# A change to a kernel

A Trainium2 kernel in raw Bass. Each change is traced through the code before it is run; then its result is given, and at the end why.

## The inputs

The reference program's inputs, by name, type and shape:

~~~text
x: float32 [4, 128, 512]
ctx_1024: float32 [4, 2048, 512]
_lenS2: int32 [4]
L0_xattn_Wq: float32 [512, 1024]
L0_xattn_Wk: float32 [512, 1024]
L0_xattn_Wv: float32 [512, 1024]
L0_xattn_Wo: float32 [1024, 512]
L0_xattn_q_norm_w: float32 [64]
L0_xattn_k_norm_w: float32 [64]
L0_attn_w_qkv: float32 [512, 3, 16, 64]
L0_attn_b_qkv: float32 [3, 16, 64]
L0_attn_w_out: float32 [16, 64, 512]
L0_attn_b_out: float32 [512]
L0_ffn_w_gate: float32 [1536, 512]
L0_ffn_w_up: float32 [1536, 512]
L0_ffn_w_down: float32 [512, 1536]
~~~

## The kernel

This version passes the check below. Parts that the changes do not touch are left out, as marked.

~~~python
from contextlib import ExitStack
import concourse.bass as bass
from concourse import mybir
F32 = mybir.dt.float32
F32R = mybir.dt.float32r
F16 = mybir.dt.float16
BF16 = mybir.dt.bfloat16
I32 = mybir.dt.int32
ALU = mybir.AluOpType
ACT = mybir.ActivationFunctionType
AX_X = mybir.AxisListType.X
ABSMAX = bass.bass_isa.ReduceOp.absmax
P = 128
B = 4
D = 512
KD = D // P
S = 2048
HEADS, HD = 16, 64
E = HEADS * HD
HH = 8
HALVES = HEADS // HH
CHUNK = 512
TILES = CHUNK // P
CHUNKS = S // CHUNK
UNITS = HALVES * B
GROUPS = HEADS // 2
PROJS = B * GROUPS * CHUNKS
PARTS = 2 * PROJS
SCORE_LAG, EXP_LAG, PV_LAG = 7, 15, 18
PV_LATER = PARTS - 12
CTX_RAWS, KTS, VS, PROBS, PTS, QS = 4, 3, 10, 10, 4, 3
PIECES = 3 * 12
WGROUP = 4
W_FIRST, W_EVERY, W_BATCH = 2, 3, PIECES // B
SIDE_COLS = (0, 2, 1, 3, 4, 5)
DRAINED = 8 + 4 * len(SIDE_COLS)
SIDES = DRAINED + 8
S_FIRST, S_EVERY, S_BATCH = 5, 4, 14
X_AT = (-1, 11, 15, 19)
Q_LOAD, Q_LOAD_KEPT = 5, 1
BQK_AT = 52
MASKS_AT = SCORE_LAG
FREE_AT = 120
X0_AT = (2, 4, 5)
Q_AT = {2: (0, 0), 18: (1, 0), 22: (2, 0), 26: (3, 0), 31: (0, 1), 35: (1, 1), 39: (2, 1), 43: (3, 1)}
Q_UNITS = list(Q_AT.values())
OUT_FIRST, NORM_AT, WO_FIRST = (257, 261, 265), (260, 264), 249
LAST_SCORES = {257: 125, 258: 126, 260: 127}
MIN_SCALE = 1e-12
QMAX = 32767.0
ROUND = 1.5 * 2.0 ** 23
VW = HD + 1
FF = 1536
KF = FF // P
BLOCK = 32
LN_EPS = 1e-5
RMS_EPS = 1e-5
C_UP, W_UP = 256.0, 8192.0
CW = 1.0 / (C_UP * W_UP)
Q_UP, K_UP, V_UP, P_UP = 32.0, 1024.0, 16.0, 4096.0
W2_UP = 16.0
PE_TURNS = PARTS - 16
WARM_DRAIN, WARM_PRODUCT = 2, 3
LN_P_UP = 8.317766166719343
S_SCALE = 1.0 / (Q_UP * K_UP * 8.0)
NEG = -1e30
LOWEST = -3e38
def wait(eng, semaphore, value):
    if not isinstance(value, int) or value > 0:
        eng.wait_ge(semaphore, value)
def program(nc, x, ctx_t, lens, wq, wk, wv, wo, q_norm, k_norm, w_qkv, b_qkv, w_out, b_out,
            w_gate, w_up, w_down, out):
    with ExitStack() as whole:
        held = {}
        def sb(name, shape, dt, ctx=whole):
            return ctx.enter_context(nc.sbuf_tensor(name, shape, dt))
        def sems(ctx, names, early=False):
            handles = [nc.alloc_semaphore(n) for n in names.split()]
            held.setdefault((id(ctx), early), []).extend(handles)
            return handles
        def give_back(ctx, early=False):
            nc.clear_and_free_semaphores(held.pop((id(ctx), early)))
        def give_all_back():
            nc.clear_and_free_semaphores([h for handles in held.values() for h in handles])
            nc.all_engine_barrier()
        whole.callback(give_all_back)
        pair = [whole.enter_context(nc.psum_tensor(f"pair{i}", [P, 4, 256], F32)) for i in range(2)]
        bank = [pair[i // 2][:, 2 * (i % 2):2 * (i % 2) + 2, :].rearrange("p a n -> p (a n)") for i in range(4)]
        bank += [whole.enter_context(nc.psum_tensor(f"bank{i}", [P, 512], F32)) for i in range(4, 8)]
        resid = sb("resid", [P, B, D], F32)
        q_kept = nc.dram_tensor("q_kept", [B, HALVES, P, 2, HH // 2, P], F16, kind="Internal").ap()
        w_kept = nc.dram_tensor("w_kept", [PIECES, P, 2 * D], F16, kind="Internal").ap()
        ident = sb("ident", [P, P], F32)
        ident16 = sb("ident16", [P, P], F16)
        half_neg = sb("half_neg", [P, 64], F32)
        side_kept = nc.dram_tensor("side_kept", [SIDES, P, 2 * D], F16, kind="Internal").ap()
        x_tops, bqk = sb("x_tops", [P, B], F32), sb("bqk", [P, HEADS], F32)
        x_scale, x_inv = sb("x_scale", [P, 1], F32), sb("x_inv", [P, 1], F32)
        raws = sb("raws", [P, CTX_RAWS * D], F32)
        ctx_raw = [raws[:, i * D:(i + 1) * D].rearrange("p (k s) -> p k s", k=KD) for i in range(CTX_RAWS)]
        xt = raws[:, :].bitcast(F16).rearrange("p (a k s) -> p a k s", a=2, k=KD)
# ... lines 102 to 127 left out
def project(nc, to, x_hi, x_lo, w_hi, w_lo, between=None):
    n = len(x_hi)
    for k in range(n):
        if between:
            between(k)
        nc.tensor.matmul(to, x_hi[k], w_hi[k], start=(k == 0), stop=False)
        nc.tensor.matmul(to, x_hi[k], w_lo[k], start=False, stop=False)
        mm = nc.tensor.matmul(to, x_lo[k], w_hi[k], start=False, stop=(k == n - 1))
    return mm
def cross_attention(nc, sems, sb, bank, g):
    with g["stages"][0] as c:
# ... lines 139 to 166 left out
        k_n = sb("k_n", [P, TILES, 2, HD], F32, c)
        k_lh = [sb(f"k_lh{i}", [P, 2, CHUNK], F16, c) for i in range(2)]
        kt = [sb(f"kt{i}", [P, 2 * TILES, P], F16, c) for i in range(KTS)]
        v_both = [sb(f"v_both{i}", [P, TILES, 2, 2, VW], F16, c) for i in range(VS)]
        v_hi, v_lo = ([v[:, :, :, part, :] for v in v_both] for part in range(2))
# ... lines 172 to 183 left out
        NB = D // BLOCK
# ... lines 185 to 217 left out
        item_hi_done, item_lo_done, proj_done = sems(c, "item_hi_done item_lo_done proj_done")
        k_sq_done, k_ms_done, k_rinv_done, k_n_done, k_hi_done, k_lo_done = sems(
            c, "k_sq_done k_ms_done k_rinv_done k_n_done k_hi_done k_lo_done")
        kt_in = sems(c, "kt_in0 kt_in1")
        pt_in = sems(c, " ".join(f"pt_in{i}" for i in range(PTS)))
        v_hi_done, v_lo_done = sems(c, "v_hi_done v_lo_done")
        s_done, s_max_done, head_max_done, neg_max_done = sems(c, "s_done s_max_done head_max_done neg_max_done")
        p_done, p_hi_done, p_lo_done, pv_done, sum_done, o_done = sems(c, "p_done p_hi_done p_lo_done pv_done o_sum_done o_done")
        pair, scores, q_bank = g["pair"], bank[4:6], bank[6]
# ... lines 227 to 229 left out
        def k_of(d):
            return pair[d % 2][:, :, 0:2 * HD].rearrange("p t (h e) -> p t h e", h=2)
        def v_of(d):
            return pair[d % 2][:, :, 2 * HD:4 * HD].rearrange("p t (h e) -> p t h e", h=2)
        def part(lag, slot):
            n = slot - lag
            return n if 0 <= n < PARTS else None
        ITEMS = {-1: [("w", 0, 0), ("w", 1, 0)] + [("c", 0, t) for t in range(4)]}
# ... lines 238 to 252 left out
        def raw_of(j):
            return probs[j][:, :].rearrange("p (k s) -> p k s", k=KD) if j < PROBS else ctx_raw[(j - PROBS) % CTX_RAWS]
        def raw_in(j):
            n, i = divmod(j - PROBS, CTX_RAWS)
            return (first_in[j], 16) if j < PROBS else (ctx_in[i], 16 * (n + 1))
        def split(slot):
            return ITEMS.get(slot, [])
        def item_rows(item):
            kind, i, j = item
            if kind == "c":
                return g["ctx_t"][i * CHUNKS + j // TILES, j % TILES]
            if kind == "w":
                return g[("wk", "wv")[i]].rearrange("(k p) n -> p k n", p=P)[:, :, 2 * HD * j:2 * HD * (j + 1)]
            return g["wq"].rearrange("(k p) n -> p k n", p=P)[:, :, D * i + P * j:D * i + P * (j + 1)]
        def item_at(part, item):
            kind, i, j = item
            if kind == "c":
                return (ctx_hi, ctx_lo)[part][:, j, :, :]
            if kind == "w":
                return (wkv_hi, wkv_lo)[part][:, :, j, 2 * HD * i:2 * HD * (i + 1)]
            return wq_at[part][:, :, P * j:P * (j + 1)]
        def q_unit(lag, slot):
            return Q_UNITS.index(Q_AT[slot - lag]) if slot - lag in Q_AT else None
        def x_batch(lag, slot):
            return X_AT.index(slot - lag) if slot - lag in X_AT else None
        def masked_chunk(slot):
            b, at = divmod(slot - MASKS_AT, 2 * CHUNKS * GROUPS)
            return (b, at // 2) if 0 <= b < B and at % 2 == 0 and at < 2 * CHUNKS else None
        def pair_of_scores(slot):
            if slot == SCORE_LAG + 1:
                return 0
            if slot > PARTS:
                return LAST_SCORES.get(slot)
            d, odd = divmod(slot - SCORE_LAG, 2)
            return d if 0 < d < PROJS and not odd else None
        def scores_read(slot):
            if slot == SCORE_LAG + 2:
                return [0, 1]
            if slot - 1 in LAST_SCORES:
                return [2 * LAST_SCORES[slot - 1], 2 * LAST_SCORES[slot - 1] + 1]
            n = slot - SCORE_LAG - 1
            return [n] if 2 <= n < 2 * min(LAST_SCORES.values()) else []
        def head_of(n):
            return 2 * (n // 8) + n % 2
        LAST = PARTS + PV_LAG
        def value_slot(n):
            return n + PV_LAG + (n < PV_LATER)
        def values_at(slot):
            return [n for n in (slot - PV_LAG - 1, slot - PV_LAG) if 0 <= n < PARTS and value_slot(n) == slot]
        def whole_unit(lag, slot):
            ends = [n for n in values_at(slot - lag) if n % 8 == 7 and n < PARTS - 1]
            return ends[0] // 8 if ends else None
        def batch_at(lag, slot):
            return NORM_AT.index(slot - lag) if slot - lag in NORM_AT else None
        def side(lag, slot):
            b, at = divmod(slot - lag, 2 * CHUNKS * GROUPS)
            j, at = divmod(at - S_FIRST, S_EVERY)
            return S_BATCH * (b - 1) + j if at == 0 and 0 <= j < S_BATCH and 1 <= b < B and S_BATCH * (b - 1) + j < SIDES else None
        def side_rows(j):
            if j < GROUPS:
                return g["wo"][j * P:(j + 1) * P, :]
            if j >= DRAINED:
                return g["w_out"][(j - DRAINED) * P:(j - DRAINED + 1) * P, :]
            n, k = SIDE_COLS[(j - GROUPS) // KD], (j - GROUPS) % KD
            return g["w_qkv"][k * P:(k + 1) * P, n * D:(n + 1) * D]
        def side_home(j):
            if j < GROUPS:
                return wo_at[:, :, j, :]
            n, k = SIDE_COLS[(j - GROUPS) // KD], (j - GROUPS) % KD
            return w_qkv_at[:, :, k, n * D:(n + 1) * D]
        def weight(lag, slot):
            b, at = divmod(slot - lag, 2 * CHUNKS * GROUPS)
            j, at = divmod(at - 2 * W_FIRST - (6 if b == 0 else 0), 2 * W_EVERY)
            return W_BATCH * b + j if at == 0 and 0 <= j < W_BATCH and 0 <= b < B else None
        def weight_rows(j):
            i, k = divmod(j, KF)
            if i < 2:
                return (g["w_gate"], g["w_up"])[i][k * P:(k + 1) * P, :]
            return g["w_down"][k // (KF // KD) * P:(k // (KF // KD) + 1) * P, k % (KF // KD) * D:(k % (KF // KD) + 1) * D]
        def q_unit_loaded(slot):
            u, at = divmod(slot - Q_LOAD_KEPT, 8)
            if at == 0 and 0 < u < B * GROUPS and u != GROUPS // 2:
                return u
            return GROUPS // 2 if slot == 8 * (GROUPS // 2) + Q_LOAD else None
        @block.sync
        def _(sp):
            def load(j):
                if j >= PROBS + CTX_RAWS:
                    sp.wait_ge(item_lo_done, j - CTX_RAWS + 1)
                sp.dma_start(raw_of(j), item_rows(item_list[j])).then_inc(raw_in(j)[0], 16)
            for j in range(PROBS + CTX_RAWS):
                load(j)
                if j == 2:
                    sp.dma_start(resid[:, 0, :], g["x"][0]).then_inc(x_in[0], 16)
            for i, n in enumerate(("q_norm", "k_norm")):
                sp.dma_start(qk_norm[:, i, :], g[n].partition_broadcast(P)).then_inc(norm_in, 16)
            sp.dma_start(lens_i[:, :], g["lens"].partition_broadcast(P)).then_inc(lens_in, 16)
            for slot in range(-1, LAST):
                if (b := x_batch(-4, slot)) is not None and b:
                    sp.dma_start(resid[:, b, :], g["x"][b]).then_inc(x_in[b], 16)
                if slot == BQK_AT:
                    for t in range(2):
                        sp.dma_start(bqk[:, :].rearrange("p (i t) -> p i t", t=2)[:, :, t],
                                     g["b_qkv"][t * E:(t + 1) * E].rearrange("(i p) -> p i", p=P),
                                     allow_slow_non_contiguous=True).then_inc(bqk_in[0], 16)
                if (n := part(EXP_LAG + 1, slot)) is not None and n < PE_TURNS:
                    sp.wait_ge(p_lo_done, n + 1)
                    wait(sp, pv_done, n - PTS + 1)
                    sp.dma_start_transpose(pt[n % PTS][:, :, :],
                                           p_parts[n % PTS][:, :, :].rearrange("p a k -> p (a k)")).then_inc(pt_in[n % PTS], 16)
                d = slot // 2 - 2
                if slot % 2 == 0 and 0 <= d < PROJS:
                    sp.wait_ge(k_lo_done, d + 1)
                    if d >= KTS:
                        sp.wait_ge(s_done, d - KTS + 1)
                    sp.dma_start_transpose(kt[d % KTS][:, :, :],
                                           k_lh[d % 2][:, :, :].rearrange("p a n -> p (a n)")).then_inc(kt_in[d % 2], 16)
                for item in split(slot):
                    if PROBS + CTX_RAWS <= no[item] + CTX_RAWS < len(item_list):
                        load(no[item] + CTX_RAWS)
                if (b := x_batch(5 if slot > 5 else 0, slot)) is not None:
                    sp.wait_ge(xl0_done, b + 1)
                    for i in range(2):
                        sp.dma_start_transpose(xt0[i][:, :, b * P:(b + 1) * P], x_parts[:, i, :]).then_inc(xt0_in[b], 16)
                if (m := q_unit(5, slot)) is not None:
                    if m == 1:
                        sp.wait_ge(s_done, CHUNKS)
                    if m == 5:
                        sp.wait_ge(q_in[GROUPS // 2 % QS], 16 * (GROUPS // 2 // QS + 1))
                    sp.wait_ge(q_lo_done, m + 1)
                    wait(sp, q_out, 16 * m)
                    sp.dma_start_transpose(q_turned.rearrange("p a h q -> p (a h) q"),
                                           q_stack[:, :, :, :].rearrange("p a h e -> p (a h e)")).then_inc(q_turned_in, 16)
                if (m := q_unit(7, slot)) is not None:
                    sp.wait_ge(q_turned_in, 16 * (m + 1))
                    sp.dma_start(g["q_kept"][Q_UNITS[m][0], Q_UNITS[m][1]], q_turned).then_inc(q_out, 16)
                u = q_unit_loaded(slot)
                if u is not None:
                    wait(sp, s_done, CHUNKS * (u - QS + 1))
                    b, group = u // GROUPS, u % GROUPS
                    if u == GROUPS // 2:
                        sp.wait_ge(q_turned_in, 16 * (Q_UNITS.index((0, 1)) + 1))
                        sp.dma_start(q_st[u % QS][:, :, :], q_turned[:, :, 0, :]).then_inc(q_in[u % QS], 16)
                    else:
                        sp.wait_ge(q_out, 16 * (Q_UNITS.index((b, group // 4)) + 1))
                        sp.dma_start(q_st[u % QS][:, :, :], g["q_kept"][b, group // 4][:, :, group % 4, :]
                                     ).then_inc(q_in[u % QS], 16)
                if (j := weight(10, slot)) is not None:
                    sp.wait_ge(w_lo_done, j + 1)
                    wait(sp, w_kept_done[j % 2], 16 * (j // 2))
                    sp.dma_start_transpose(w_turned[j % 2][:, :, :],
                                           w_parts[j % 2][:, :, :].rearrange("p a n -> p (a n)")).then_inc(w_turned_in[j % 2], 16)
                if (u := whole_unit(4, slot)) is not None:
                    sp.wait_ge(ol_done, u + 1)
                    sp.dma_start_transpose(ot[:, u // GROUPS, :, u % GROUPS, :],
                                           o_parts[u % 2][:, :, :].rearrange("p a n -> p (a n)")).then_inc(ot_in[u % 2], 16)
                if (b := batch_at(4, slot)) is not None:
                    sp.wait_ge(item_lo_done, len(item_list))
                    sp.wait_ge(xl_done, b + 1)
                    sp.dma_start_transpose(xt[:, :, :, b * P:(b + 1) * P].rearrange("p a k s -> p (a k) s"),
                                           xn_parts[b % 2][:, :, :].rearrange("p a n -> p (a n)")).then_inc(xt_in[b], 16)
                if 0 <= (j := slot - WO_FIRST) < GROUPS:
                    if j == 0:
                        for i in range(2):
                            sp.wait_ge(side_kept_done[i], 16 * SIDES // 2)
                    sp.wait_ge(proj_done, PARTS - GROUPS + 1 + j)
                    sp.dma_start(side_home(j), side_kept[j].rearrange("p (a n) -> p a n", a=2)).then_inc(side_in[j // 4], 16)
                if slot == PARTS:
                    sp.wait_ge(proj_done, PARTS)
                for j in range(GROUPS + 3 * (slot - PARTS - 2), GROUPS + 3 * (slot - PARTS - 1)):
                    if GROUPS <= j < DRAINED:
# ... lines 424 to 427 left out
        def _(pool):
# ... lines 429 to 431 left out
            def x_root(b):
                pool.wait_ge(agg0, b + 1)
                nc.gpsimd.tensor_scalar(var_eps0[:, b:b + 1], mean_var0[:, b, 1:2], LN_EPS, None, ALU.add).then_inc(v_eps0, 1)
                pool.wait_ge(v_eps0, b + 1)
                nc.gpsimd.tensor_tensor(rstd0[:, b:b + 1], var_eps0[:, b:b + 1], half_neg[:, 0:1], ALU.pow).then_inc(rs0, 1)
            def x_low(b):
                pool.wait_ge(xh0_done, b + 1)
                nc.gpsimd.tensor_tensor(x_parts[:, 1, :], x_rows[:, :], x_parts[:, 0, :], ALU.subtract).then_inc(xl0_done, 1)
            def keys_low(d):
                pool.wait_ge(k_hi_done, d + 1)
                nc.gpsimd.tensor_tensor(k_lh[d % 2][:, 1, :], k_n[:, :, :, :].rearrange("p t h e -> p (t h e)"),
                                        k_lh[d % 2][:, 0, :], ALU.subtract).then_inc(k_lo_done, 1)
            nc.gpsimd.iota(key_no[:, :], [[1, CHUNK]], base=0, channel_multiplier=0,
                           allow_small_or_imprecise_dtypes=True).then_inc(ready, 1)
# ... lines 446 to 456 left out
            for slot in range(LAST):
# ... lines 458 to 464 left out
                d = slot // 2 - 1
                if slot > PARTS and slot % 2 == 0 and d - 1 < PROJS:
                    keys_low(d - 1)
                if (n := part(EXP_LAG + 1, slot)) is not None:
# ... lines 469 to 471 left out
                if slot <= PARTS and slot % 2 == 0 and 0 <= d - 1:
                    keys_low(d - 1)
                if slot % 2 == 0 and 0 <= d < PROJS:
                    pool.wait_ge(k_ms_done, d + 1)
                    wait(pool, k_n_done, d - 1)
                    nc.gpsimd.tensor_tensor(k_rinv[d % 2][:, :], k_ms[d % 2][:, :], half_neg[:, 0:2 * TILES],
                                            ALU.pow).then_inc(k_rinv_done, 1)
                if (m := q_unit(2, slot)) is not None:
                    pool.wait_ge(q_ms_done, m + 1)
                    if m == 0:
                        pool.wait_ge(norm_done, 1)
                    nc.gpsimd.tensor_tensor(q_rinv[m % 2][:, :], q_ms[m % 2][:, :], half_neg[:, 0:HH], ALU.pow).then_inc(q_rinv_done, 1)
                    pool.wait_ge(q_rinv_done, m + 1)
                    nc.gpsimd.tensor_tensor(q_sq, q_rinv[m % 2][:, :].unsqueeze(2).to_broadcast([P, HH, HD]),
                                            norm_w[:, :].unsqueeze(1).to_broadcast([P, HH, HD]), ALU.mult).then_inc(q_rw_done, 1)
                if (b := x_batch(1, slot)) is not None and b:
                    x_root(b)
                if (b := x_batch(4, slot)) is not None and b:
                    x_low(b)
                if (j := weight(3, slot)) is not None:
                    pool.wait_ge(w_inv_done, j + 1)
                    pool.wait_ge(w_up_done, j + 1)
                    nc.gpsimd.tensor_tensor(w_raw[j % 2][:, :, :], w_raw[j % 2][:, :, :],
                                            w_inv[:, :].unsqueeze(2).to_broadcast([P, NB, BLOCK]), ALU.mult).then_inc(w_div_done, 1)
                if (j := weight(5, slot)) is not None:
                    pool.wait_ge(w_int_done, j + 1)
                    nc.gpsimd.tensor_tensor(w_raw[j % 2][:, :, :], w_raw[j % 2][:, :, :],
                                            w_up[j % 2][:, :].unsqueeze(2).to_broadcast([P, NB, BLOCK]), ALU.mult).then_inc(w_deq_done, 1)
                if (u := whole_unit(3, slot)) is not None:
                    pool.wait_ge(oh_done, u + 1)
                    nc.gpsimd.tensor_tensor(o_parts[u % 2][:, 1, :], o_n[u % 2][:, :, :].rearrange("p h e -> p (h e)"),
                                            o_parts[u % 2][:, 0, :], ALU.subtract).then_inc(ol_done, 1)
                if (b := batch_at(1, slot)) is not None:
                    pool.wait_ge(agg, b + 1)
                    nc.gpsimd.tensor_scalar(var_eps[:, b:b + 1], mean_var[:, b, 1:2], LN_EPS, None, ALU.add).then_inc(v_eps, 1)
                    pool.wait_ge(v_eps, b + 1)
                    nc.gpsimd.tensor_tensor(rstd[:, b:b + 1], var_eps[:, b:b + 1], half_neg[:, 0:1], ALU.pow).then_inc(rs, 1)
                if (b := batch_at(4, slot)) is not None:
                    pool.wait_ge(xh_done, b + 1)
                    nc.gpsimd.tensor_tensor(xn_parts[b % 2][:, 1, :], xn[b % 2], xn_parts[b % 2][:, 0, :],
                                            ALU.subtract).then_inc(xl_done, 1)
        @block.scalar
        def _(act):
            def item_high(item):
                n, (kind, i, j) = no[item], item
                act.wait_ge(*raw_in(n))
                if kind == "c" and i:
                    act.wait_ge(proj_done, 2 * CHUNKS * (GROUPS * i - 1) + j // 2 + 1)
                if kind == "w" and j >= 6:
                    act.wait_ge(qp_done, 2 * B)
                if kind == "q" and i:
                    act.wait_ge(qp_done, B)
                nc.scalar.activation(item_at(0, item), raw_of(n), ACT.Copy,
                                     scale=C_UP if kind == "c" else W_UP).then_inc(item_hi_done, 1)
            def x_high(b):
                act.wait_ge(x0_done, b + 1)
                if b:
                    act.wait_ge(xt0_in[b - 1], 32)
                nc.scalar.activation(x_parts[:, 0, :], x_rows[:, :], ACT.Copy).then_inc(xh0_done, 1)
            for slot in range(-1, LAST):
                d = slot // 2 - 1
                if slot % 2 == 0 and 0 <= d < PROJS:
                    act.wait_ge(proj_done, 2 * d + 2)
                    if d == 0:
                        act.wait_ge(consts, 2)
                    wait(act, k_ms_done, d)
                    nc.scalar.activation(k_sq[:, :, :, 0:HD], k_of(d), ACT.Square, scale=1.0 / (8.0 * K_UP)).then_inc(k_sq_done, 1)
                    if d == 0:
                        act.wait_ge(ready, 1 + 2 * VS)
                    if d >= VS:
                        act.wait_ge(pv_done, 2 * (d - VS) + 2)
                    nc.scalar.activation(v_hi[d % VS][:, :, :, 0:HD], v_of(d), ACT.Copy,
                                         scale=V_UP * CW).then_inc(v_hi_done, 1)
                if (n := part(EXP_LAG, slot)) is not None:
                    act.wait_ge(neg_max_done, head_of(n) + 1)
                    nc.scalar.activation(probs[n % PROBS][:, :], probs[n % PROBS][:, :], ACT.Exp, scale=S_SCALE,
                                         bias=neg_max[head_of(n) % 4][:, 0:1]).then_inc(p_done, 1)
                for i, item in enumerate(split(slot)):
                    item_high(item)
                    if slot == -1 and i == X0_AT[2]:
                        x_high(0)
                if (b := x_batch(3, slot)) is not None and b:
                    x_high(b)
                if (m := q_unit(1, slot)) is not None:
                    act.wait_ge(qp_done, m + 1)
                    wait(act, q_w_done, m)
                    nc.scalar.activation(q_sq, q_bank[:, :].rearrange("p (h e) -> p h e", h=HH), ACT.Square,
                                         scale=1.0 / W_UP).then_inc(q_sq_done, 1)
                if (m := q_unit(4, slot)) is not None:
                    act.wait_ge(q_w_done, m + 1)
                    wait(act, q_turned_in, 16 * m)
                    nc.scalar.activation(q_stack[:, 0, :, :], q_raw, ACT.Copy).then_inc(q_hi_done, 1)
                if (n := part(EXP_LAG, slot)) is not None:
                    act.wait_ge(p_done, n + 1)
                    if n - PTS < PE_TURNS:
                        wait(act, pt_in[n % PTS], 16 * (n // PTS))
                    else:
                        act.wait_ge(pt_turned, n - PTS - PE_TURNS + 1)
                    nc.scalar.activation(p_parts[n % PTS][:, 0, :], probs[n % PROBS][:, :], ACT.Copy).then_inc(p_hi_done, 1)
                if slot % 2 == 1 and 0 <= d < PROJS:
                    act.wait_ge(k_n_done, d + 1)
                    wait(act, kt_in[d % 2], 16 * (d // 2))
                    nc.scalar.activation(k_lh[d % 2][:, 0, :], k_n[:, :, :, :].rearrange("p t h e -> p (t h e)"),
                                         ACT.Copy).then_inc(k_hi_done, 1)
                if (j := weight(7, slot)) is not None:
                    act.wait_ge(w_deq_done, j + 1)
                    wait(act, w_turned_in[j % 2], 16 * (j // 2))
                    nc.scalar.activation(w_parts[j % 2][:, 0, :], w_raw[j % 2][:, :, :].rearrange("p a i -> p (a i)"),
                                         ACT.Copy).then_inc(w_hi_done, 1)
                if (j := weight(0, slot)) is not None:
                    wait(act, w_lo_done, j - 1)
                    nc.scalar.dma_start(w_raw[j % 2][:, :, :].rearrange("p a i -> p (a i)"), weight_rows(j)).then_inc(w_in[j % 2], 16)
                if (j := weight(13, slot)) is not None:
                    act.wait_ge(w_turned_in[j % 2], 16 * (j // 2 + 1))
                    nc.scalar.dma_start(g["w_kept"][j], w_turned[j % 2][:, :, :].rearrange("p a i -> p (a i)")).then_inc(w_kept_done[j % 2], 16)
                if (j := side(0, slot)) is not None:
                    if j < 2:
                        act.wait_ge(xl0_done, B)
                        act.wait_ge(q_lo_done, len(Q_UNITS))
                    wait(act, side_lo_done, j - 1)
# ... lines 592 to 615 left out
        def _(dve):
            def item_low(item):
                n = no[item]
                dve.wait_ge(item_hi_done, n + 1)
                nc.vector.scalar_tensor_tensor(item_at(1, item), raw_of(n), C_UP if item[0] == "c" else W_UP,
                                               item_at(0, item), ALU.mult, ALU.subtract).then_inc(item_lo_done, 1)
            def x_moments(b):
                dve.wait_ge(x_in[b], 16)
                nc.vector.bn_stats(stats0[:, b, :], resid[:, b, :]).then_inc(stat0, 1)
                dve.wait_ge(stat0, b + 1)
                nc.vector.bn_aggr(mean_var0[:, b, :], stats0[:, b, :]).then_inc(agg0, 1)
            def x_normed(b):
                dve.wait_ge(rs0, b + 1)
                wait(dve, xl0_done, b)
                nc.vector.tensor_scalar(x_rows[:, :], resid[:, b, :], mean_var0[:, b, 0:1], rstd0[:, b:b + 1],
                                        ALU.subtract, ALU.mult).then_inc(x0_done, 1)
            def left_of_batches():
                dve.wait_ge(lens_in, 16)
                nc.vector.tensor_copy(lens_f[:, :], lens_i[:, :]).then_inc(lens_done, 1)
                dve.wait_ge(lens_done, 1)
                for k in range(CHUNKS):
                    nc.vector.tensor_scalar(left[:, :, k], lens_f[:, :], float(-CHUNK * k), None, ALU.add).then_inc(left_done, 1)
                dve.wait_ge(left_done, CHUNKS)
            for slot in range(-1, LAST):
# ... lines 640 to 651 left out
                for m in scores_read(slot):
                    u, k, h = m // 8, m % 8 // 2, m % 2
                    head, b = 2 * u + h, u // GROUPS
                    if u % GROUPS == 0 and h == 0:
                        dve.wait_ge(mask_done, CHUNKS * b + k + 1)
                    dve.wait_ge(s_done, m // 2 + 1)
                    if m == 0:
                        dve.wait_ge(item_lo_done, PROBS)
# ... lines 660 to 672 left out
                if slot % 2 == 0:
                    if 0 <= d < PROJS:
                        dve.wait_ge(k_sq_done, d + 1)
                        wait(dve, k_rinv_done, d - 1)
# ... lines 677 to 679 left out
                        nc.vector.scalar_tensor_tensor(v_lo[d % VS][:, :, :, 0:HD], v_of(d), V_UP * CW,
                                                       v_hi[d % VS][:, :, :, 0:HD], ALU.mult, ALU.subtract).then_inc(v_lo_done, 1)
                if slot % 2 == 1 and 0 <= d < PROJS:
                    dve.wait_ge(k_rinv_done, d + 1)
                    wait(dve, k_lo_done, d)
                    nc.vector.tensor_tensor(k_n[:, :, :, :], k_of(d),
                                            k_rinv[d % 2][:, :].rearrange("p (t h) -> p t h", h=2).unsqueeze(3).to_broadcast(
# ... lines 687 to 771 left out
        def _(pe):
# ... lines 773 to 790 left out
            def scored(slot):
                if (m := pair_of_scores(slot)) is not None:
                    u = m // CHUNKS
                    pe.wait_ge(kt_in[m % 2], 16 * (m // 2 + 1))
                    if u == 0:
                        pe.wait_ge(q_turned_in, 16)
# ... lines 797 to 799 left out
                    for i, (q_part, k_part) in enumerate(((0, 0), (1, 0), (0, 1))):
                        for h in range(2):
                            rows = slice(HD * h, HD * (h + 1))
                            q_now = q_turned[rows, q_part, 0, :] if u == 0 else q_st[u % QS][rows, q_part, :]
                            mm = nc.tensor.matmul(scores[h][:, :], q_now,
                                                  kt[m % KTS][rows, TILES * k_part:TILES * (k_part + 1), :].rearrange(
                                                      "p t k -> p (t k)"), start=(i == 0), stop=(i == 2))
                    mm.then_inc(s_done, 1)
            def out_projected(slot):
                for b in range(len(OUT_FIRST)):
# ... lines 810 to 812 left out
                    if first == 0:
                        pe.wait_ge(k_n_done, PROJS - (b < 2))
                        pe.wait_ge(v_lo_done, PROJS - (b < 2))
                        for i in range(2):
                            pe.wait_ge(ot_in[i], 16 * GROUPS // 2 * (b + 1))
# ... lines 818 to 826 left out
            for slot in range(LAST):
                d = slot // 2
                if d < PROJS:
                    b, group = d // CHUNKS // GROUPS, d // CHUNKS % GROUPS
                    if slot % 2 == 0:
# ... lines 832 to 855 left out
                if (n := part(EXP_LAG + 2, slot)) is not None and n >= PE_TURNS:
# ... lines 857 to 860 left out
                    if n == PE_TURNS + 1:
                        pe.wait_ge(k_n_done, PROJS)
                        pe.wait_ge(v_lo_done, PROJS)
                    wait(pe, pt_copied, n - PE_TURNS - 1)
                    for i in range(2 * TILES):
# ... lines 866 to 871 left out
def self_attention(nc, sems, sb, bank, g):
    with g["stages"][1] as c:
# ... lines 874 to 877 left out
        HALF, TURNED = 2 * P, 11
        last_o, last_rec, last_parts = g["o_n"][1], g["o_rec"][1], g["o_parts"][1]
        last_new = bank[7][:, 0:4 * VW].rearrange("p (h a v) -> p h v a", h=2, a=2)
        NORMS = [("out", 2), ("out", 3)] + [("again", b) for b in range(B)]
        RING = ([("qk", 0, i) for i in range(7)] + [("out", 3)] + [("qk", 0, i) for i in range(7, 16)]
                + [("v", 0, n) for n in range(2)] + [("qk", 1, i) for i in range(16)]
                + [("v", b, n) for b in range(1, 4) for n in range(2)] + [("again", b) for b in range(4)])
        at = {key: n for n, key in enumerate(RING)}
        split_no = {key: sum(k[0] in ("qk", "v") for k in RING[:n + 1]) for n, key in enumerate(RING)}
        EARLY = at["qk", 1, 15] + 1
        RING_BANKS = [(6, 7, 0, 1)[n % 4] if n < EARLY else 6 + (n + 1) % 2 for n in range(len(RING))]
# ... lines 889 to 919 left out
        TOPS_BEFORE, CENTRED, CENTRED_TOP, X_TOP, X_ONE, X_SCALE, X_INV = range(1, 8)
# ... lines 921 to 924 left out
        ots_in = sems(c, "ots_in0 ots_in1")
        s_done, max_done, neg_done, exp_done, ph_done, pl_done, pv_done = sems(
            c, "att_s att_max_done att_neg att_exp att_ph att_pl att_pv")
        rec_done, o_done, oh_done, ol_done = sems(c, "att_rec_done att_o att_oh att_ol")
# ... lines 929 to 931 left out
        SCALE = 1.0 / (W2_UP * W2_UP * 8.0)
        block = c.enter_context(nc.Block())
        def bank_of(key):
            return bank[RING_BANKS[at[key]]]
        def last_half(side):
            return bank[0][:, 0:HALF] if side else bank_of(("again", B - 1))[:, 0:HALF]
        def score_bank(j):
            return bank[2 + 2 * (j % 2) + j // 2]
# ... lines 940 to 944 left out
            def x_turned(m):
                sp.wait_ge(xl_done, m + 1)
                sp.dma_start_transpose(xt[:, :, :, (2 + m) * P:(3 + m) * P].rearrange("p a k s -> p (a k) s"),
                                       xn_parts[m][:, :, :].rearrange("p a n -> p (a n)")).then_inc(xt_in[2 + m], 16)
            def p_turned(n):
                sp.wait_ge(pl_done, n + 1)
                wait(sp, pv_done, n - TURNED + 1)
                sp.dma_start_transpose(pt[n % TURNED][:, :, :], p_parts[n % 3][:, :, :].rearrange("p a n -> p (a n)")).then_inc(
                    pt_in[n % 3], 16)
            def o_turned(n):
                sp.wait_ge(ol_done, n + 1)
                sp.dma_start_transpose(ots[n // 2][:, n % 2, :, :], o_parts[n % 2][:, :, :].rearrange("p a n -> p (a n)")
                                       ).then_inc(ots_in[n % 2], 16)
            def weights_turned(js):
                for j in js:
                    sp.dma_start(g["wt"][j], g["w_kept"][j].rearrange("p (a i) -> p a i", i=P)).then_inc(wt_in[j // WGROUP], 16)
# ... lines 961 to 994 left out
            def bias_added(b):
                nc.gpsimd.tensor_tensor(resid[:, b, :], resid[:, b, :], b_out[:, :], ALU.add).then_inc(b_added, 1)
            def root(m):
                pool.wait_ge(agg, m + 1)
                nc.gpsimd.tensor_scalar(var_eps[:, m:m + 1], mean_var[:, m, 1:2], LN_EPS, None, ALU.add).then_inc(v_eps, 1)
                pool.wait_ge(v_eps, m + 1)
                nc.gpsimd.tensor_tensor(rstd[:, m:m + 1], var_eps[:, m:m + 1], half_neg[:, 0:1], ALU.pow).then_inc(rs, 1)
            def x_low(m):
                pool.wait_ge(xh_done, m + 1)
                nc.gpsimd.tensor_tensor(xn_parts[m][:, 1, :], xn[m][:, :], xn_parts[m][:, 0, :], ALU.subtract).then_inc(xl_done, 1)
            def p_low(n):
                pool.wait_ge(ph_done, n + 1)
                nc.gpsimd.tensor_tensor(p_parts[n % 3][:, 1, :], probs[n % 4][:, :, :].rearrange("p h k -> p (h k)"),
                                        p_parts[n % 3][:, 0, :], ALU.subtract).then_inc(pl_done, 1)
            def o_low(n):
                pool.wait_ge(oh_done, n + 1)
                nc.gpsimd.tensor_tensor(o_parts[n % 2][:, 1, :], o_n[n % 2][:, :, :].rearrange("p h e -> p (h e)"),
                                        o_parts[n % 2][:, 0, :], ALU.subtract).then_inc(ol_done, 1)
# ... lines 1013 to 1036 left out
        def _(pe):
            def placed(key):
                if at[key] == 1:
                    pe.wait_ge(last_o_done, 1)
                wait(pe, ring_free, bank_free[at[key]])
                return bank_of(key)
# ... lines 1043 to 1070 left out
            def out_projected(key, parts, weights, between=None):
                to = placed(key)
                for k in range(GROUPS):
                    if between and k == GROUPS - 3:
                        between()
                    hi, lo = parts(k)
                    nc.tensor.matmul(to[:, :], hi, weights[:, 0, k, :], start=(k == 0), stop=False)
                    nc.tensor.matmul(to[:, :], hi, weights[:, 1, k, :], start=False, stop=False)
                    mm = nc.tensor.matmul(to[:, :], lo, weights[:, 0, k, :], start=False, stop=(k == GROUPS - 1))
                mm.then_inc(ring_done, 1)
            def out(b):
                for i in range(2):
                    pe.wait_ge(ot_in[i], 16 * GROUPS // 2 * (b + 1))
                    pe.wait_ge(side_in[i], 64)
                out_projected(("out", b), lambda k: (ot[:, b, 0, k, :], ot[:, b, 1, k, :]), w_out_at)
            def again(b, between=None):
                for i in range(2):
                    pe.wait_ge(ots_in[i], 16 * (b + 1))
                    pe.wait_ge(w_out_in[i], 64)
                out_projected(("again", b), lambda k: (ots[b][:, k // 4, k % 4, :], ots[b][:, k // 4, 4 + k % 4, :]), w_out_at, between)
# ... lines 1091 to 1103 left out
            def scored(b):
# ... lines 1105 to 1108 left out
                for i in range(GROUPS):
# ... lines 1110 to 1118 left out
                    if i % 4 == 3:
                        mm.then_inc(s_done, 1)
            def valued(n):
                b, j = n // 4, n % 4
# ... lines 1123 to 1133 left out
            def rows_turned(b):
                pe.wait_ge(max_done, 16 * B)
                pe.wait_ge(xn_done, 2 + b + 1)
                for k in range(KD):
                    nc.tensor.transpose(bank[2 + k][:, b * P:(b + 1) * P], xn2[:, b, k * P:(k + 1) * P], ident[:, :])
            def busy(times):
                pe.wait_ge(ring_free, at["again", 2] + 1)
                for i in range(times):
                    nc.tensor.matmul(bank_of(("again", 2))[:, :], ident16[:, :], ident16[:, :].unsqueeze(1).to_broadcast([P, 4, P]), start=True,
                                     stop=True)
# ... lines 1144 to 1177 left out
            def last_values():
                valued(14)
                valued(15)
# ... lines 1181 to 1195 left out
            def high_qk(half, i):
                key, s = ("qk", half, i), slice(half * HALF, (half + 1) * HALF)
                act.wait_ge(ring_done, at[key] + 1)
                nc.scalar.activation(qk_hi[:, i, s], bank_of(key)[:, 0:HALF], ACT.Identity, bias=bqk[:, i:i + 1]).then_inc(ring_hi, 1)
            def high_v(b, n):
                key = ("v", b, n)
                act.wait_ge(ring_done, at[key] + 1)
                nc.scalar.activation(v_hi[:, b, 8 * n:8 * n + 8, 0:HD], bank_of(key)[:, :].rearrange("p (h e) -> p h e", h=8),
                                     ACT.Copy).then_inc(ring_hi, 1)
            def x_high(m):
                act.wait_ge(xn_done, m + 1)
                act.wait_ge(xt_in[m], 16)
                nc.scalar.activation(xn_parts[m][:, 0, :], xn[m][:, :], ACT.Copy).then_inc(xh_done, 1)
            def powers(n):
                act.wait_ge(neg_done, n + 1)
                for i in range(4):
                    nc.scalar.activation(probs[n % 4][:, i, :], probs[n % 4][:, i, :], ACT.Exp, scale=SCALE,
                                         bias=neg_max[n % 4][:, i:i + 1]).then_inc(exp_done, 1)
                act.wait_ge(exp_done, 4 * (n + 1))
                wait(act, pt_in[n % 3], 16 * (n // 3))
                nc.scalar.activation(p_parts[n % 3][:, 0, :], probs[n % 4][:, :, :].rearrange("p h k -> p (h k)"),
                                     ACT.Copy).then_inc(ph_done, 1)
            def o_high(n):
                act.wait_ge(o_done, n + 1)
                wait(act, ots_in[n % 2], 16 * (n // 2))
                nc.scalar.activation(o_parts[n % 2][:, 0, :], o_n[n % 2][:, :, :].rearrange("p h e -> p (h e)"),
                                     ACT.Copy).then_inc(oh_done, 1)
# ... lines 1223 to 1267 left out
        def _(dve):
            def low_qk(half, i):
                key, s = ("qk", half, i), slice(half * HALF, (half + 1) * HALF)
                dve.wait_ge(ring_hi, split_no[key])
                nc.vector.scalar_tensor_tensor(qk_lo[:, i, s], bank_of(key)[:, 0:HALF], bqk[:, i:i + 1], qk_hi[:, i, s], ALU.add,
                                               ALU.subtract).then_inc(ring_free, 1)
            def low_v(b, n):
                key = ("v", b, n)
                dve.wait_ge(ring_hi, split_no[key])
                nc.vector.tensor_tensor(v_lo[:, b, 8 * n:8 * n + 8, 0:HD], bank_of(key)[:, :].rearrange("p (h e) -> p h e", h=8),
                                        v_hi[:, b, 8 * n:8 * n + 8, 0:HD], ALU.subtract).then_inc(ring_free, 1)
            def summed(key):
                b, m = key[1], NORMS.index(key)
                dve.wait_ge(ring_done, at[key] + 1)
                if key[0] == "again":
                    dve.wait_ge(b_added, b + 1)
                nc.vector.scalar_tensor_tensor(resid[:, b, :], bank_of(key)[:, :], 1.0 / (V_UP * W2_UP), resid[:, b, :], ALU.mult,
                                               ALU.add).then_inc(ring_free, 1)
                dve.wait_ge(ring_free, at[key] + 1)
                nc.vector.bn_stats(stats[:, m, :], resid[:, b, :]).then_inc(stat, 1)
                dve.wait_ge(stat, m + 1)
                nc.vector.bn_aggr(mean_var[:, m, :], stats[:, m, :]).then_inc(agg, 1)
            def normed(key):
                b, m = key[1], NORMS.index(key)
                dve.wait_ge(rs, m + 1)
                to = xn[m][:, :] if key[0] == "out" else xn2[:, b, :]
                if key == ("again", 0):
                    dve.wait_ge(ring_done, at["v", 3, 1] + 1)
                nc.vector.tensor_scalar(to, resid[:, b, :], mean_var[:, m, 0:1], rstd[:, m:m + 1], ALU.subtract,
                                        ALU.mult).then_inc(xn_done, 1)
                if key[0] == "again":
                    dve.wait_ge(xn_done, m + 1)
                    nc.vector.tensor_reduce(x_tops[:, b:b + 1], xn2[:, b, :], AX_X, ALU.max,
                                            apply_absolute_value=True).then_inc(top_done, 1)
# ... lines 1302 to 1330 left out
            def maxed(n):
                dve.wait_ge(s_done, n // 2 + 1)
                wait(dve, neg_done, n - 1)
                wait(dve, pl_done, n - 3)
# ... lines 1335 to 1343 left out
            def divided(n):
                dve.wait_ge(pv_done, 2 * n + 2)
                wait(dve, o_done, n - 1)
                nc.vector.reciprocal(rec[n % 2][:, :, :], pv[:, :, :, HD]).then_inc(rec_done, 1)
                dve.wait_ge(rec_done, n + 1)
                wait(dve, ol_done, n - 1)
                nc.vector.tensor_tensor(o_n[n % 2][:, :, :].rearrange("p (h a) e -> p a h e", a=2), pv[:, :, :, 0:HD],
                                        rec[n % 2][:, :, :].unsqueeze(3).to_broadcast([P, 2, 4, HD]), ALU.mult).then_inc(o_done, 1)
# ... lines 1352 to 1414 left out
def bank_pair(pair):
    return pair[:, :, :].rearrange("p (a t) n -> p a (t n)", a=2)[:, :, 0:4 * VW].rearrange("p a (h v) -> p a h v", v=VW)
def feed_forward(nc, sems, sb, bank, g, out):
    I16, U16 = mybir.dt.int16, mybir.dt.uint16
    UNIT = 1.0 / 65536.0
    GATE, ACTED, UP, PRODUCT = range(4)
    LATER = {5: 10, 7: 11}
    BARE_TILES = tuple(range(1, KF))
    BARE = {k: i for i, k in enumerate(BARE_TILES)}
    SIGN = -2 ** 31
    KEPT_BY = (13, 13, 14, 14, 15, 16, 16, 17, 17, 18, 19, 19)
    TOPS_BY = (KF, KF, KF, KF, KF + 1, KF + 1, KF + 1, KF + 1, KF + 2, KF + 2, KF + 2, KF + 2)
    with ExitStack() as c:
# ... lines 1428 to 1444 left out
        both = sb("both", [P, 1], F32, c)
# ... lines 1446 to 1464 left out
        def halves(k):
            return [slice(0, B * P // 2), slice(B * P // 2, B * P)] if k == 0 else [slice(0, B * P)]
        def split_no(k, i):
            return i + 1 if k == 0 else k + 2
        @block.sync
        def _(sp):
            for j in range(2 * KF, PIECES):
                n = j - 2 * KF
                sp.dma_start(wd[:, n % (KF // KD), :, :, n // (KF // KD), :].rearrange("p a k o -> p (a k) o"),
                             g["w_kept"][j].rearrange("p (a i) -> p a i", i=P)).then_inc(wt_in[j // WGROUP], 16)
            for b in range(B):
                sp.wait_ge(rows_done, b + 1)
                sp.dma_start(out[b], y[:, b, :]).then_inc(sent, 16)
            sp.wait_ge(sent, 16 * B)
        @block.gpsimd
        def _(pool):
            for k in range(KF):
                pool.wait_ge(sig_done, k + 1)
                wait(pool, act_done, k - 1)
                nc.gpsimd.tensor_scalar(sig_i[k % 2][:, :], sig[k % 2][:, :], 65536.0, None, ALU.mult).then_inc(sigi_done, 1)
            pool.wait_ge(raw_done, 2)
            nc.gpsimd.tensor_scalar(gate_i[:, 0, :], gate_raw[:, 0, :], raw_inv[:, ACTED:ACTED + 1], None, ALU.mult).then_inc(gi_pool_done, 1)
        @block.tensor
        def _(pe):
            def top_spread(i):
                pe.wait_ge(mine_done, i + 1)
                nc.tensor.matmul(spread[:, 0:P], mine[:, i:i + 1].to_broadcast([P, P]), ident[:, :], start=True,
                                 stop=True).then_inc(spread_done, 1)
            def between(m, k):
                if (m, k) == (KF, 3):
                    top_spread(GATE)
                if (m, k) == (2 * KF - 2, 2):
                    top_spread(ACTED)
            def busy(to, times):
                for i in range(times):
                    nc.tensor.matmul(to[:, :], ident16[:, :], ident16[:, :].unsqueeze(1).to_broadcast([P, 4, P]), start=True, stop=True)
# ... lines 1501 to 1533 left out
            for k in range(KF):
                for b in range(B):
# ... lines 1536 to 1541 left out
                    mm = nc.tensor.matmul(down[b][:, :], o_lo[k % 3][:, at], down_hi, start=False, stop=(k == KF - 1))
                    if b == B - 1 or k == KF - 1:
                        mm.then_inc(down_done, 1)
        @block.scalar
        def _(act):
            def kept(m):
                act.wait_ge(y_done, m + 1)
                nc.scalar.activation((gate_raw, up_raw)[m // KF][:, m % KF, :], ring[m % 4][:, :], ACT.Copy,
                                     scale=1.0 / W_UP).then_inc(kept_done, 1)
            def gate_int(k):
                nc.scalar.activation(gate_i[:, k, :], gate_raw[:, k, :], ACT.Copy, scale=raw_inv[:, GATE:GATE + 1]).then_inc(gate_done, 1)
# ... lines 1553 to 1571 left out
            def acted_int(k):
                nc.scalar.activation(gate_i[:, k, :], gate_raw[:, k, :], ACT.Abs if k in BARE else ACT.Copy,
                                     scale=raw_inv[:, ACTED:ACTED + 1]).then_inc(gi_done, 1)
# ... lines 1575 to 1595 left out
            def raw_inverse(i, least_scale):
                dve.wait_ge(spread_done, i + 1)
                nc.vector.tensor_reduce(one[:, i:i + 1], spread[:, 0:P], AX_X, ALU.max).then_inc(one_done, 1)
                dve.wait_ge(one_done, i + 1)
                nc.vector.tensor_scalar(raw_scale[:, i:i + 1], one[:, i:i + 1], 1.0 / QMAX, least_scale, ALU.mult,
                                        ALU.max).then_inc(raw_scale_done, 1)
                dve.wait_ge(raw_scale_done, i + 1)
                nc.vector.reciprocal(raw_inv[:, i:i + 1], raw_scale[:, i:i + 1]).then_inc(raw_done, 1)
            def scaled(i, times):
                nc.vector.tensor_scalar(scale[:, i:i + 1], raw_scale[:, i:i + 1], times, None, ALU.mult).then_inc(scale_done, 1)
            def top(to, src, done):
                nc.vector.tensor_reduce(to, src, AX_X, ALU.max, apply_absolute_value=True).then_inc(done, 1)
# ... lines 1608 to 1619 left out
            def top_of_raw(m):
                dve.wait_ge(kept_done, m + 1)
                top(tops[:, m // KF, m % KF:m % KF + 1], (gate_raw, up_raw)[m // KF][:, m % KF, :], tops_done)
# ... lines 1623 to 1664 left out
            def top_of_product(k):
                dve.wait_ge(prod_done, k + 1)
                top(tops[:, 3, k:k + 1], products[k][:, :], t4_done)
            def signs(k):
                bits = up_raw[:, k, :].bitcast(I32)
                nc.vector.tensor_tensor(bits, bits, gate_raw[:, k, :].bitcast(I32), ALU.bitwise_xor).then_inc(xor_done, 1)
            def signed(k):
                dve.wait_ge(xor_done, BARE[k] + 1)
                nc.vector.scalar_tensor_tensor(products[k][:, :].bitcast(I32), up_raw[:, k, :].bitcast(I32), SIGN, products[k][:, :].bitcast(I32),
                                               ALU.bitwise_and, ALU.bitwise_or).then_inc(signed_done, 1)
# ... lines 1675 to 1713 left out
_OUTS = [((4, 128, 512), "float32")]
def kernel(**inputs):
# ... lines 1716 to 1719 left out
    def whole(name):
        return _np.ascontiguousarray(inputs[name])
# ... lines 1722 to 1733 left out
    args = [nc.dram_tensor(f"in_{n}_dram", a.shape, _mybir.dt.from_np(a.dtype), kind="ExternalInput").ap()
            for n, a in laid.items()]
    for i, (shape, dtype) in enumerate(_OUTS):
        args.append(nc.dram_tensor(f"out_{i}_dram", shape, _mybir.dt.from_np(_np.dtype(dtype)), kind="ExternalOutput").ap())
# ... lines 1738 to 1741 left out
~~~

## The check

Each version is built for the chip and then run in the instruction-level simulator with its race detector on. The run must end, and the outputs must be finite and agree with the reference within bounds. A version can fail by a data race, a semaphore race, a deadlock, NaN or inf, wrong values, a read of memory that it has not written, or a refusal by the build. The simulator fills memory that was never written with NaN and refuses most reads of bytes that still belong to an earlier tile. The race detector takes semaphore waits and drains, with what follows from them, as order. Queue order serves between TensorE's matmuls and transposes, except in the row-tile case below; on another engine it does not order a compute instruction's write after an earlier compute instruction's read, whatever the distance. It also counts as data races, when nothing orders them, two engines on one PSUM bank and 32-partition quadrant, reads included; two matmuls from different row tiles of one tiling mode into one bank and quadrant; and two Pool instructions in which different Q7 cores both read or both write the same 16 partitions, the cores being counted from each operand's start partition. A wait on an engine's compute instruction covers its earlier compute instructions. Most reads of SBUF or PSUM bytes last written under another tensor's name are refused, padding included.

## Change 1, to the kernel above

~~~diff
--- before.py
+++ after.py
@@ -39,6 +39,7 @@
 X_AT = (-1, 11, 15, 19)
 Q_LOAD, Q_LOAD_KEPT = 5, 1
 BQK_AT = 52
+KEYS_MOVED = 8
 MASKS_AT = SCORE_LAG
 FREE_AT = 120
 X0_AT = (2, 4, 5)
@@ -329,6 +330,8 @@
             if i < 2:
                 return (g["w_gate"], g["w_up"])[i][k * P:(k + 1) * P, :]
             return g["w_down"][k // (KF // KD) * P:(k // (KF // KD) + 1) * P, k % (KF // KD) * D:(k % (KF // KD) + 1) * D]
+        def turned_by_sync(d):
+            return d < KEYS_MOVED or d >= PROJS - 4
         def q_unit_loaded(slot):
             u, at = divmod(slot - Q_LOAD_KEPT, 8)
             if at == 0 and 0 < u < B * GROUPS and u != GROUPS // 2:
@@ -361,7 +364,7 @@
                     sp.dma_start_transpose(pt[n % PTS][:, :, :],
                                            p_parts[n % PTS][:, :, :].rearrange("p a k -> p (a k)")).then_inc(pt_in[n % PTS], 16)
                 d = slot // 2 - 2
-                if slot % 2 == 0 and 0 <= d < PROJS:
+                if slot % 2 == 0 and 0 <= d < PROJS and turned_by_sync(d):
                     sp.wait_ge(k_lo_done, d + 1)
                     if d >= KTS:
                         sp.wait_ge(s_done, d - KTS + 1)
@@ -529,6 +532,12 @@
                     act.wait_ge(xt0_in[b - 1], 32)
                 nc.scalar.activation(x_parts[:, 0, :], x_rows[:, :], ACT.Copy).then_inc(xh0_done, 1)
             for slot in range(-1, LAST):
+                d = (slot - 1) // 2 - 2
+                if slot % 2 == 1 and 0 <= d < PROJS and not turned_by_sync(d):
+                    act.wait_ge(k_lo_done, d + 1)
+                    act.wait_ge(s_done, d - KTS + 1)
+                    nc.scalar.dma_start_transpose(kt[d % KTS][:, :, :],
+                                                  k_lh[d % 2][:, :, :].rearrange("p a n -> p (a n)")).then_inc(kt_in[d % 2], 16)
                 d = slot // 2 - 1
                 if slot % 2 == 0 and 0 <= d < PROJS:
                     act.wait_ge(proj_done, 2 * d + 2)
~~~

### Trace

1. Hunks, in the diff's order.
 - `KEYS_MOVED = 8`: a constant only.
 - `turned_by_sync(d)`: true for d < 8 and d >= PROJS - 4. PROJS = 4·8·4 = 128, so it is true for 0..7 and 124..127.
 - SP: the `kt` transpose, with its `k_lo_done` and `s_done` waits, is now issued only for those d.
 - ACT: at odd slots, at the loop top, it waits `k_lo_done` and `s_done`, then transposes `k_lh[d % 2]` into `kt[d % KTS]` and increments `kt_in[d % 2]` by 16.

2. Which keys run where? ACT uses `d = (slot - 1) // 2 - 2`, so d = 8 falls at slot 21, d = 60 at 125 and d = 123 at 251. SP covers d = 7 at slot 18, then d = 124 at slot 252. Slot -1 gives d = -3, which is skipped. Each d from 0 to 127 is turned once. The later `d = slot // 2 - 1` restores the name before its old uses.

3. Is the source written before ACT's transpose reads it? `k_hi` for d is issued by ACT at slot 2d+3 (slot 19 for d = 8). Pool's `keys_low` waits `k_hi_done >= d + 1`, writes part 1 and increments `k_lo_done`. ACT waits `k_lo_done >= d + 1` at slot 2d+5. Both halves are ordered, the high half by way of Pool. The semaphore rather than ACT's queue closes this.

4. Can `k_lh[d % 2]` be overwritten while it is being read? `k_hi` of d waits `kt_in[d % 2] >= 16 * (d // 2)`. For d = 10 that is 80, meaning d = 0, 2, 4, 6 and 8 have landed. d = 8 was issued at slot 21, and `k_hi` of d = 10 comes at slot 23, later on the same engine, so ACT does not wait on a DMA it has yet to issue. `keys_low` of d = 10 follows that `k_hi`.

5. Does `kt_in` now collect unordered increments from two queues? At the first switch, d = 8 on ACT needs `k_lo_done >= 9`, hence `k_hi` of 8, which waited `kt_in[0] >= 64`: d = 6 on SP had landed. d = 9 likewise needs `kt_in[1] >= 64`. At the return, d = 124 on SP needs `k_lo_done >= 125`, hence `kt_in[0] >= 992` = 16·62, so d = 122 on ACT had landed. Only one increment is in flight per semaphore. The Trainium skill's DMA page warns of two DMAs sharing a semaphore; this chain keeps them apart, and PE's `16 * (m // 2 + 1)` names exactly one set.

6. Is `kt[d % 4]` free? Its last reader is pair d-4, and ACT waits `s_done >= d - 3`: for d = 8 that is 5, covering pairs 0..4; for d = 123 it is 120. That pair also waited for the slot's earlier DMA. The dropped `if d >= KTS` does no harm, since d >= 8.

7. Can ACT block in a circle? At slot 21 it needs Pool's slot 20, where `keys_low(8)` stands after the p-low of n = 4, fed by ACT slot 19. It also needs pair 4, which PE scores at slot 7 + 8 = 15. At slot 125, d = 60 needs pair 56 at PE slot 119 and Pool slot 124, whose p-low n = 108 comes from ACT slot 123. At 251 the needs are pair 119 at slot 245 and Pool slot 250. PE's pair d comes at slot 2d+7, after ACT's 2d+5. Everything visible points to earlier slots; part of `scored` is left out, but its waits also preceded the change.

8. Did SP's later DMAs lean on the removed waits? `q_st` loads keep `wait(sp, s_done, ...)`, `pt` keeps `p_lo_done` and `pv_done`, `load` keeps `item_lo_done`, `q_turned` keeps `q_out` and its `s_done`, and `side_home` keeps `proj_done`. None of the printed ones relied on the `kt` waits alone.

9. Is the operand legal? The transpose is issued from ACT (HWDGE), with F16 data and an SBUF destination, in the same shapes. No space is added.

10. Are two transposing streams in flight together? SP still issues `pt`, `ot` and `w_turned` transposes while ACT issues `kt`, and no line waits across them. The Trainium skill states that such streams silently corrupt both destinations on the chip. Their bytes are disjoint (`pt`, `kt`), so this is no memory race of the kind the check names. If the simulator models it, values go wrong; the stated check does not list it.

11. Weighing: every memory and semaphore order closes. The riskiest new access is ACT's write to `kt`, closed by `act.wait_ge(s_done, d - KTS + 1)`. The remaining hazard is the concurrent transposes in step 10, which matters on the chip but probably not in the simulator. The forecast is a pass, with wrong values as the alternative.

Verdict before the run: it passes the check (chance of passing: 69 in 100).

### Result

The version failed with a data race.

~~~text
RaceCondition: Serialization hazard (transpose DMA then transpose DMA): the earlier instruction completes at semaphore $224 >= 16 and engine Activation has only waited for $224 >= 0 when the current instruction issues; two descriptor streams (different issuing engines or SWDGE queues) may have crossbar transposes in flight at the same time. On trn2 both complete with status ok while whole source rows can land in the wrong columns of both destinations. Make that engine wait for the value the earlier instruction completes at, its full completion count: a smaller count, or waiting only until the earlier instruction has issued, is not enough.
Earlier instruction:
I-142 :  SP DmaTransposeAnt wait:S[p_lo_done]>=3 out=[dt.float16@pt2_set:[[1024, 128], [128, 8], [1, 128]]] in=[dt.float16@p_parts2_set:[[1024, 128], [1, 1024]]] tile_src_rows=16 tile_src_cols=128  update:S[pt_in2]+=16
Current instruction:
I-3006 : ACT DmaTransposeAnt wait:S[s_done]>=6 out=[dt.float16@kt2_set:[[1024, 128], [128, 8], [1, 128]]] in=[dt.float16@k_lh0_set:[[1024, 128], [1, 1024]]] tile_src_rows=16 tile_src_cols=128  update:S[kt_in0]+=16
~~~

## Trying a fix

Step 10 found it: `I-142`, SP's `pt2` transpose for n = 2, completes at $224 (`pt_in2`) >= 16, but ACT's `kt` transpose for d = 8 (`I-3006`) has waited for 0 there. A repair must order SP and ACT transposes both ways.

~~~diff
--- before.py
+++ after.py
@@ -359,4 +359,7 @@
                                      g["b_qkv"][t * E:(t + 1) * E].rearrange("(i p) -> p i", p=P),
                                      allow_slow_non_contiguous=True).then_inc(bqk_in[0], 16)
+                d = (slot - 1) // 2 - 2
+                if slot % 2 == 1 and 0 <= d < PROJS and not turned_by_sync(d):
+                    sp.wait_ge(kt_in[d % 2], 16 * (d // 2 + 1))
                 if (n := part(EXP_LAG + 1, slot)) is not None and n < PE_TURNS:
                     sp.wait_ge(p_lo_done, n + 1)
@@ -537,4 +540,16 @@
                     act.wait_ge(k_lo_done, d + 1)
                     act.wait_ge(s_done, d - KTS + 1)
+                    act.wait_ge(kt_in[(d - 1) % 2], 16 * ((d - 1) // 2 + 1))
+                    for before in range(-1 if d == KEYS_MOVED else slot - 2, slot):
+                        if (n := part(EXP_LAG + 1, before)) is not None and n < PE_TURNS:
+                            act.wait_ge(pt_in[n % PTS], 16 * (n // PTS + 1))
+                        if (b := x_batch(5, before)) is not None:
+                            act.wait_ge(xt0_in[b], 32)
+                        if (m := q_unit(5, before)) is not None:
+                            act.wait_ge(q_turned_in, 16 * (m + 1))
+                        if (j := weight(10, before)) is not None:
+                            act.wait_ge(w_turned_in[j % 2], 16 * (j // 2 + 1))
+                        if (u := whole_unit(4, before)) is not None:
+                            act.wait_ge(ot_in[u % 2], 16 * (u // 2 + 1))
                     nc.scalar.dma_start_transpose(kt[d % KTS][:, :, :],
                                                   k_lh[d % 2][:, :, :].rearrange("p a n -> p (a n)")).then_inc(kt_in[d % 2], 16)
~~~

ACT now waits for every SP transpose of earlier slots, `kt` of d = 7 included, and SP's transposes from that slot on wait for ACT's. The streams alternate, so neither overlaps the other. The new risk is a circle: ACT at slot s needs SP's slot s - 1, whose printed needs reach back no further than slot s - 1. Left-out waits on the Vector or Tensor engine could still close one, which is less likely than a pass. Chance of passing: 83 in 100.

The patched version passed the check.

The run confirms that waits in both directions satisfy the check; the patched version was not run on a chip. The patch cures the fault and keeps keys 8 to 123 on ACT. It gives up all overlap between the two engines' transposes. For d >= 9 the added `kt_in` wait on ACT's own previous transpose is redundant: SP has already waited for that transpose at slot s - 2, before the `pt` transpose of that slot, for which ACT waits as well. The try's "reach back no further than slot s - 1" is wrong as worded: those needs reach to slot s - 1 at the latest and also to earlier slots, such as ACT's `p_hi` copy of slot s - 2, and this is why they close no circle. Neither hunk was run alone.

## Why change 1 failed

The message and the Trainium skill's DMA page give the rule: a later stream's first transpose must wait for the earlier stream's full completion count, and disjoint destinations do not help. Before the change every printed transpose in this stage was issued from SP, so all shared one stream. A chip would be at risk too: the skill page reports silent corruption of both outputs, although whether this pair overlaps in time is not run.

The trace in hindsight. Step 10 found the hazard and then let it go: "Their bytes are disjoint (`pt`, `kt`), so this is no memory race of the kind the check names." It assumed, unchecked, that a race detector knows only byte overlap, and step 11 kept this as an unlikely case of wrong values. The skill's own rule, the wait for the full completion count, should have been applied to the first ACT transpose as an ordering condition, and then to SP's next one, as the patched version does.

Step 10's "no line waits across them" is also too broad. ACT does wait on `pt_in` and `kt_in`, but for n = 2 only afterwards, in slot 21.

Step 6 misread `KTS` as 4; the tuple `CTX_RAWS, KTS, VS, PROBS, PTS, QS = 4, 3, 10, 10, 4, 3` makes it 3. The last reader is pair d-3 and the wait is d-2: 6 for d = 8, 121 for d = 123. Step 7's pairs become 5, 57 and 120, at slots 17, 121 and 247; its conclusion that they precede ACT's transposes still holds.

To carry over. When a change moves a DMA transpose to another issuing engine, check that the later stream's first transpose waits for the full completion count of every earlier transpose on the other stream, even where the buffers are disjoint, and check the same at each switch back.
